# State-space long convolution, masking and a quantised gated feed-forward layer

A Trainium2 kernel in raw Bass, and a series of changes to it. Each change is traced through the code, then its result is given.

Raw engine programs on SP, DVE, Pool, ACT and PE build convolution filters, then convolve one tile per body while gate, up and down weights are quantised and turned in the same bodies, and finally run the feed-forward tiles. The asserts, the printed slices and the four filter banks of 16 heads fix L = 1024, B = 64, H = 64, FC = 22 and TILES = 32, hence GU_ITERS = 22, DOWN_FIRST = 23 and WEIGHT_ITERS = 31. Eight PSUM banks are shared: two for x, two for y, two for weights, banks[6] for ps_m and banks[7] for ps_i. ps_m carries both the per-tile maxima for DVE and, twice, the transposed weight scales for ACT. Only counted semaphores order the engines, and DMAs add 16 each.

## The inputs

The reference program's inputs, by name, type and shape:

~~~text
x: float32 [64, 64, 1024]
itok_B_78_3631: int32 [64]
L0_cond_log_dt: float32 [64]
L0_cond_C: float32 [64, 64, 2]
L0_cond_log_A_real: float32 [64, 64]
L0_cond_A_imag: float32 [64, 64]
L0_cond_D: float32 [64]
L0_ffn_w_gate: float32 [2752, 1024]
L0_ffn_w_up: float32 [2752, 1024]
L0_ffn_w_down: float32 [1024, 2752]
~~~

## The kernel

This version passes the check below. Parts that the changes do not touch are left out, as marked.

~~~python
import math
from contextlib import ExitStack
import concourse.bass as bass
from concourse import mybir
ALU = mybir.AluOpType
ACT = mybir.ActivationFunctionType
F32 = mybir.dt.float32
F32R = mybir.dt.float32r
BF16 = mybir.dt.bfloat16
I32 = mybir.dt.int32
X = mybir.AxisListType.X
P = 128
QMAX = 127.0
S_MIN = 1e-8
ROUND = 1.5 * 2.0**23
TURN_RAD = 6.283185
def split_dims(x_shape, gate_shape):
    B, H, L = x_shape
    F = gate_shape[0]
    return dict(
        B=B, H=H, L=L, F=F,
        C=L // P,
        TILES=B * H // P,
        FC=-(-F // P),
        KROW=L + P,
    )
def unit_slot(d, par, u):
    start = par * (2 * d["F"] - 2 * d["L"]) + u * d["L"]
    return slice(start, start + d["L"])
# ... lines 30 to 39 left out
def load_toeplitz(sp, k_rev, toep, t_loaded, i, par, hh, L, KROW):
    slot = 2 * par + hh
    src = bass.AP(tensor=k_rev.tensor, offset=(2 * i + hh) * KROW, ap=[[1, P], [1, L]])
    sp.dma_start(toep[:, slot, :], src).then_inc(t_loaded[slot], 16)
def load_rows(sp, x, x_bufs, x_loaded, i, par, B):
    for hh in range(2):
        sp.dma_start(x_bufs[par][hh * B:(hh + 1) * B, :],
                     x[:, bass.ds(2 * i + hh, 1), :].squeeze(1)).then_inc(x_loaded[par], 16)
def long_filters(nc, ctx, d, banks, log_dt, C, log_A_real, A_imag, D, lengths, k_rev, ident, ones, identb, rounder, mask, scratch,
                 x, w_gate, w_up, w_f32, toep, x_bufs, t_loaded, x_loaded, w_loaded):
    H, B, L, NC = d["H"], d["B"], d["L"], d["C"]
    N = log_A_real.shape[1]
    H2 = H // 2
    R = 32
    Q = L // R
# ... lines 55 to 57 left out
    def sb(shape, dt=F32):
        n = math.prod(shape[1:])
        view = scratch[0:shape[0], used[0]:used[0] + n]
        used[0] += n
        assert used[0] <= scratch.shape[1]
        view = view if dt == F32 else view.bitcast(dt)
        return view if len(shape) == 2 else view.rearrange("p (a b) -> p a b", a=shape[1])
    def sem(name):
        return ctx.enter_context(nc.semaphore(name))
# ... lines 67 to 90 left out
    HB = 512 // R
# ... lines 92 to 112 left out
    def over(k):
        return cols[:, k, :].unsqueeze(2).to_broadcast([P, H2, R])
    (A_RE, A, FRAC, RED, TURN, TANH, EM1, EXPA, RE, IM, SIN, COS, NORM, T0, CT_RE, CT_IM,
     W_RE, W_IM, N_IM, C0, C1, BB) = range(22)
    def s(k):
        return small[:, k, :]
    count = [0]
    reached = {}
    def on_sync(sp):
# ... lines 122 to 134 left out
        for b in range(len(ps_k)):
# ... lines 136 to 143 left out
            sp.dma_start(heads.rearrange("a (q r) -> q a r", r=R),
                         k_sb[:, b % 2, first:first + HB]).then_inc(k_stored, 16)
        sp.wait_ge(k_stored, 16 + 16 * len(ps_k))
    def on_vector(dve):
        def tick(ins):
            count[0] += 1
            ins.then_inc(dve_step, 1)
            dve.wait_ge(dve_step, count[0])
# ... lines 152 to 235 left out
    def on_gpsimd(pool):
        pool.memset(ident[:], 0.0).then_inc(const_step, 1)
        pool.memset(last_one[:], 0.0).then_inc(const_step, 1)
        pool.memset(d_rows[:], 0.0)
        pool.memset(zeros[:], 0.0)
# ... lines 241 to 250 left out
        pool.wait_ge(const_step, 3)
        pool.tensor_copy(identb[:], ident[:]).then_inc(consts_ready, 1)
        pool.wait_ge(loaded, 64)
        pool.wait_ge(dve_step, reached["real"])
# ... lines 255 to 278 left out
    def copy_filters(act, half):
        for b in (2 * half, 2 * half + 1):
            act.wait_ge(dve_step, reached["tables", half])
            act.wait_ge(k_done, b + 1)
            first = b // 2 * HB
            act.activation(k_sb[:, b % 2, first:first + HB, :], ps_k[b][:], ACT.Copy).then_inc(k_copied, 1)
    def on_tensor(pe):
        pe.wait_ge(consts_ready, 1)
        pe.wait_ge(dve_step, reached["small"])
        for k, src in enumerate((A, FRAC, CT_RE, CT_IM)):
            last = pe.transpose(ps_cols[:, k, :], s(src), ident[0:H2, 0:H2])
        last.then_inc(cols_done, 1)
        for b in range(len(ps_k)):
            hp, first = b % 2, b // 2 * HB
            pe.matmul(ps_k[b][:], last_one[:], d_rows[0:1, hp, first:first + HB, :], start=True, stop=False,
                      skip_group_check=True).then_inc(d_added, 1)
        make_filters(pe, 0)
    def make_filters(pe, half):
        first = half * HB
        pe.wait_ge(dve_step, reached["tables", half])
        pe.wait_ge(d_added, 2 * half + 2)
        last = [None, None]
        for j in range(HB):
            for hp in range(2):
                rows = slice(N * hp, N * hp + N)
                pe.matmul(ps_k[2 * half + hp][:, j, :], high_re[rows, first + j, :], cosine[rows, 1, first + j, :],
                          start=False, stop=False, skip_group_check=True)
            for hp in range(2):
                rows = slice(N * hp, N * hp + N)
                last[hp] = pe.matmul(ps_k[2 * half + hp][:, j, :], high_im[rows, first + j, :],
                                     sine[rows, 1, first + j, :], start=False, stop=True, skip_group_check=True)
        for hp in range(2):
            last[hp].then_inc(k_done, 1)
    return dict(sync=on_sync, vector=on_vector, gpsimd=on_gpsimd, scalar=on_scalar, tensor=on_tensor,
                copy_filters=copy_filters, make_filters=make_filters, k_copied=k_copied, k_stored=k_stored)
def convolve_and_pack(nc, ctx, d, banks, filters, x, w_gate, w_up, w_down, k_rev, xq_dram, s_dram, ident, ones, identb, rounder, mask,
                      wgu, wd, sx_all, w_f32, toep, u, tail, x_bufs, t_loaded, x_loaded, w_loaded):
    B, H, L, F, NC, TILES, FC, KROW = (d[k] for k in ("B", "H", "L", "F", "C", "TILES", "FC", "KROW"))
    GU_ITERS = FC
    DOWN_TILES = L // P
    DOWN_FIRST = GU_ITERS + 1
    WEIGHT_ITERS = DOWN_FIRST + DOWN_TILES
    GU_UNITS = 2 * GU_ITERS
    BATCHES = -(-FC // NC)
    assert WEIGHT_ITERS <= TILES and BATCHES == 3 and F % 64 == 0 and FC % 2 == 0
    def sb(name, shape, dt=F32):
        return ctx.enter_context(nc.sbuf_tensor(name, shape, dt))
    def sem(name):
        return ctx.enter_context(nc.semaphore(name))
    w_int = sb("w_int", [P, FC * P], BF16)
    w_inv = sb("w_inv", [P, 2, 2])
    w_max = sb("w_max", [P, 2])
    w_s = sb("w_s", [P, 2])
    s_cols = sb("s_cols", [P, GU_UNITS + DOWN_TILES])
    s_rows = sb("s_rows", [GU_UNITS + DOWN_TILES, P])
    y = tail[:, 0:2 * L].rearrange("p (k c h b) -> p k c h b", k=2, c=NC, h=2)
    xq = tail[:, 2 * L:2 * L + L // 2].bitcast(BF16).rearrange("p (c t) -> p c t", c=NC)
    y_max, diag = tail[:, 5 * L // 2:5 * L // 2 + P], tail[:, 5 * L // 2 + P:5 * L // 2 + 2 * P]
    t_max = sb("t_max", [P, 1])
    t_s = sb("t_s", [P, 1])
    t_inv = sb("t_inv", [P, 1])
    ps_x = banks[0:2]
    ps_y = [b[:].rearrange("p (c b) -> p c b", c=NC) for b in banks[2:4]]
    ps_w = [b[:].bitcast(BF16).rearrange("p (c t) -> p c t", c=NC) for b in banks[4:6]]
    ps_m, ps_i = (b[:, 0:P] for b in banks[6:8])
    k_copied, k_stored = filters["k_copied"], filters["k_stored"]
    down_loaded = [sem(f"down_loaded{j}") for j in range(2)]
    x_turned = sem("x_turned")
    u_done = sem("u_done")
    conv_done = sem("conv_done")
    y_masked = sem("y_masked")
    y_max_done = sem("y_max_done")
    max_turned = sem("max_turned")
    scale_step = sem("scale_step")
    diag_ready = sem("diag_ready")
    inv_spread = sem("inv_spread")
    y_scaled = sem("y_scaled")
    xq_ready = sem("xq_ready")
    xq_stored = sem("xq_stored")
    rows_loaded = sem("rows_loaded")
    scales_loaded = sem("scales_loaded")
    w_step = sem("w_step")
    w_inv_ready = sem("w_inv_ready")
    w_rounded = sem("w_rounded")
    w_int_ready = sem("w_int_ready")
    w_turned = sem("w_turned")
    w_placed = sem("w_placed")
    s_turned = sem("s_turned")
    s_copied = sem("s_copied")
    s_stored = sem("s_stored")
    def row_of(i):
        return min(P * i, F - P) if isinstance(i, int) else P * i
    stage = ["gu"]
    def gate_stage(i):
        return i < GU_ITERS if isinstance(i, int) else stage[0] == "gu"
    def has(i, end):
        return not isinstance(i, int) or i < end
    def slot(par, u):
        return unit_slot(d, par, u)
    def down_slot(par):
        return (par + DOWN_FIRST) % 2
    def down_half(par):
        return slice(down_slot(par) * F, (down_slot(par) + 1) * F)
    def down_stage(i):
        return DOWN_FIRST <= i < WEIGHT_ITERS if isinstance(i, int) else stage[0] == "down"
    def weight_turn(i):
        return i if gate_stage(i) else i - (DOWN_FIRST - GU_ITERS)
    def down_cols(k):
        return slice(k * L, min(F, (k + 1) * L))
    def turn_cols(k):
        return slice(k * L, min(FC * P, (k + 1) * L))
    def pieces(i, k):
        return 2 * i + k if gate_stage(i) else BATCHES * i + (GU_UNITS - BATCHES * DOWN_FIRST) + k
    def run(eng, body, between=lambda: None):
        body(0, 0)
        body(1, 1)
        stage[0] = "gu"
        with eng.Fori(2, GU_ITERS - 5, 2) as i:
            body(i, 0)
            body(i + 1, 1)
        for i in range(GU_ITERS - 4, DOWN_FIRST):
            body(i, i % 2)
        between()
        stage[0] = "down"
        with eng.Fori(DOWN_FIRST, WEIGHT_ITERS - 3, 2) as i:
            body(i, DOWN_FIRST % 2)
            body(i + 1, 1 - DOWN_FIRST % 2)
        for i in range(WEIGHT_ITERS - 2, TILES):
            body(i, i % 2)
    def on_sync(sp):
        def load_t(i, par, hh):
            load_toeplitz(sp, k_rev, toep, t_loaded, i, par, hh, L, KROW)
        def load_x(i, par):
            load_rows(sp, x, x_bufs, x_loaded, i, par, B)
        def load_gu(i, par, u):
            sp.dma_start(w_f32[:, slot(par, u)], (w_gate, w_up)[u][bass.ds(row_of(i), P), :]).then_inc(
                w_loaded[2 * par + u], 16)
        def load_down(i, par):
            sp.dma_start(w_f32[:, down_half(par)],
                         w_down[bass.ds((i - DOWN_FIRST) * P, P), :]).then_inc(down_loaded[down_slot(par)], 16)
        def body(i, par):
            if gate_stage(i):
                if has(i, GU_ITERS - 2):
                    sp.wait_ge(w_int_ready, pieces(i, 0) + 1)
                    load_gu(i + 2, par, 0)
            if has(i, TILES - 2):
                sp.wait_ge(x_turned, 2 * i + 2)
                load_x(i + 2, par)
                sp.wait_ge(conv_done, 2 * i + 1)
                load_t(i + 2, par, 0)
            if down_stage(i) and has(i, WEIGHT_ITERS - 2):
                sp.wait_ge(w_int_ready, pieces(i, BATCHES))
                load_down(i + 2, par)
            if gate_stage(i) and has(i, GU_ITERS - 2):
                sp.wait_ge(w_int_ready, pieces(i, 1) + 1)
                load_gu(i + 2, par, 1)
            if isinstance(i, int) and GU_ITERS - 2 <= i < GU_ITERS:
                first = DOWN_FIRST + i - (GU_ITERS - 2)
                sp.wait_ge(w_int_ready, pieces(i, 1) + 1)
                load_down(first, first % 2)
            if isinstance(i, int) and i == TILES - 2:
                sp.wait_ge(x_turned, 2 * i + 2)
                sp.wait_ge(xq_stored, 32)
                slots = tile_slots(x_bufs[0], NC)
                for k in range(2):
                    sp.dma_start(slots[:, k].rearrange("p c t -> p (c t)"),
                                 xq_dram[k:k + 1, :, :].squeeze(0)).then_inc(rows_loaded, 16)
                sp.wait_ge(w_int_ready, pieces(WEIGHT_ITERS - 1, BATCHES - 1) + 1)
                for g in range(2):
                    sp.dma_start(w_f32[:, g * F:(g + 1) * F],
                                 s_dram[g:g + 1, 0:F].to_broadcast([P, F])).then_inc(scales_loaded, 16)
            if isinstance(i, int) and i == TILES - 1:
                store_scales(1)
            if not isinstance(i, int) or i >= 1:
                store_xq(i - 1)
            if has(i, TILES - 2):
                sp.wait_ge(conv_done, 2 * i + 2)
                load_t(i + 2, par, 1)
            if isinstance(i, int) and i == TILES - 1:
                store_xq(i)
        def store_xq(i):
            sp.wait_ge(xq_ready, i + 1)
            sp.dma_start(xq_dram[bass.ds(i, 1), :, :].squeeze(0), xq[:].rearrange("p c t -> p (c t)")).then_inc(xq_stored, 16)
        def store_scales(part):
            sp.wait_ge(s_copied, part + 1)
            full = FC - 1
            if part == 0:
                for g in range(2):
                    sp.dma_start(s_dram[g, 0:full * P].rearrange("(t p) -> t p", p=P),
                                 s_rows[g * FC:g * FC + full, :]).then_inc(s_stored, 16)
                    sp.dma_start(s_dram[g, full * P:F].rearrange("(a p) -> a p", a=1),
                                 s_rows[g * FC + full:(g + 1) * FC, P - (F - full * P):P]).then_inc(s_stored, 16)
                sp.wait_ge(s_stored, 64)
            else:
                sp.dma_start(s_dram[2, 0:L].rearrange("(t p) -> t p", p=P),
                             s_rows[0:DOWN_TILES, :]).then_inc(s_stored, 16)
                sp.wait_ge(s_stored, 80)
        run(sp, body, lambda: store_scales(0))
# ... lines 477 to 479 left out
    def on_gpsimd(pool):
        def unround(i, par, k, turned):
            if gate_stage(i):
                pool.wait_ge(w_rounded, 2 * i + k + 1)
                src, out = w_f32[:, slot(par, k)][:, ::-1], w_int[:, k * L:(k + 1) * L]
            else:
                pool.wait_ge(w_rounded, i + GU_UNITS - DOWN_FIRST + 1)
                cols = down_cols(k)
                src, out = w_f32[:, down_half(par)][:, cols], w_int[:, cols]
            if turned is not None:
                pool.wait_ge(w_turned, turned)
            if not gate_stage(i) and k == BATCHES - 1:
                pool.tensor_tensor(w_int[:, F:FC * P], w_f32[:, down_half(par)][:, F - (FC * P - F):F],
# ... lines 493 to 496 left out
        def body(i, par):
            if gate_stage(i):
                unround(i, par, 1, pieces(i, 1) - 1 if not isinstance(i, int) or i >= 1 else None)
            elif down_stage(i):
                unround(i, par, 2, pieces(i, 0))
            if not gate_stage(i) and has(i, WEIGHT_ITERS - 1):
                unround(i + 1, 1 - par, 0, pieces(i, 0) + 1 if down_stage(i) else GU_UNITS)
            if gate_stage(i) and has(i, GU_ITERS - 1):
                unround(i + 1, 1 - par, 0, pieces(i, 0) + 1)
            if not gate_stage(i) and has(i, WEIGHT_ITERS - 1):
                unround(i + 1, 1 - par, 1, pieces(i, 1) + 1 if down_stage(i) else GU_UNITS)
        run(pool, body)
    def on_scalar(act):
        def take_u(i, par, k):
            half = slice(k * NC // 2, (k + 1) * NC // 2)
            act.wait_ge(x_turned, 2 * i + k + 1)
            if not isinstance(i, int) or i >= 2:
                act.wait_ge(conv_done, 2 * i - 2)
            act.activation(u[:, par, :, half, :], ps_x[k][:].rearrange("p (c h b) -> p h c b", h=2, b=B),
                           ACT.Copy).then_inc(u_done, 1)
        def round_gu(i, par, u):
            act.wait_ge(w_inv_ready, i + 1)
            cols = slot(par, u)
            act.activation(w_f32[:, cols], w_f32[:, cols], ACT.Copy, scale=w_inv[:, par, u:u + 1],
                           bias=ROUND).then_inc(w_rounded, 1)
        def round_down(i, par):
            act.wait_ge(w_inv_ready, weight_turn(i) + 1)
            cols = down_half(par)
            act.activation(w_f32[:, cols], w_f32[:, cols], ACT.Copy, scale=w_inv[:, par, 0:1],
                           bias=ROUND).then_inc(w_rounded, 1)
        def place_w(i, par, k):
            if isinstance(i, int) and i == 0 and k == 0:
                act.wait_ge(k_stored, 80)
            act.wait_ge(w_turned, pieces(i, k) + 1)
            if gate_stage(i):
                dst = wgu[:, :, bass.ds(row_of(i) + k * F, P)]
                act.activation(dst, ps_w[k][:], ACT.Copy).then_inc(w_placed, 1)
                return
            bank = ps_w[(BATCHES * down_slot(par) + k) % 2]
            cols = bass.ds((i - DOWN_FIRST) * P, P)
            whole = min(NC, FC - NC * k)
            act.activation(wd[:, NC * k:NC * k + whole, cols], bank[:, 0:whole, :], ACT.Copy).then_inc(w_placed, 1)
        for k in range(2):
            take_u(0, 0, k)
# ... lines 541 to 543 left out
        def body(i, par):
            if gate_stage(i):
                if not isinstance(i, int) or i >= 1:
                    place_w(i - 1, 1 - par, 1)
            elif isinstance(i, int) and i == GU_ITERS:
                place_w(i - 1, 1 - par, 1)
            if has(i, TILES - 1):
                take_u(i + 1, 1 - par, 0)
                take_u(i + 1, 1 - par, 1)
            if gate_stage(i):
                if has(i, GU_ITERS - 1):
                    round_gu(i + 1, 1 - par, 0)
            elif down_stage(i):
                place_w(i, par, 0)
                place_w(i, par, 1)
            if not gate_stage(i) and has(i, WEIGHT_ITERS - 1):
                round_down(i + 1, 1 - par)
            if gate_stage(i):
                place_w(i, par, 0)
            if gate_stage(i):
                if has(i, GU_ITERS - 1):
                    round_gu(i + 1, 1 - par, 1)
            elif down_stage(i):
                place_w(i, par, 2)
            if isinstance(i, int) and i == GU_ITERS:
                act.wait_ge(s_turned, 1)
                act.activation(s_rows[0:GU_UNITS, :], ps_m[0:GU_UNITS, :], ACT.Copy).then_inc(s_copied, 1)
            if isinstance(i, int) and i == WEIGHT_ITERS - 1:
                act.wait_ge(s_stored, 64)
                act.wait_ge(s_turned, 2)
                act.activation(s_rows[0:DOWN_TILES, :], ps_m[0:DOWN_TILES, :], ACT.Copy).then_inc(s_copied, 1)
        run(act, body)
    def on_vector(dve):
        def first_max(i, par):
            dve.wait_ge(w_loaded[2 * par], 8 * i - 8 * par + 16)
            dve.tensor_reduce(w_max[:, 0:1], w_f32[:, slot(par, 0)], X, ALU.max, apply_absolute_value=True)
        def scale_w(i, par):
            n = 2 if gate_stage(i) else 1
            if gate_stage(i):
                dve.wait_ge(w_loaded[2 * par + 1], 8 * i - 8 * par + 16)
                ins = dve.tensor_reduce(w_max[:, 1:2], w_f32[:, slot(par, 1)], X, ALU.max,
                                        apply_absolute_value=True)
            else:
                q = down_slot(par)
                dve.wait_ge(down_loaded[q], 8 * (i - DOWN_FIRST) - 8 * q + 16)
                ins = dve.tensor_reduce(w_max[:, 0:1], w_f32[:, down_half(par)], X, ALU.max,
                                        apply_absolute_value=True)
            ins.then_inc(w_step, 1)
            turn = weight_turn(i)
# ... lines 593 to 595 left out
            if not isinstance(i, int) or i >= 2:
                if gate_stage(i):
                    rounded = 2 * i - 2
                else:
                    rounded = GU_UNITS if isinstance(i, int) and i < DOWN_FIRST + 2 else i + GU_UNITS - DOWN_FIRST - 1
                dve.wait_ge(w_rounded, rounded)
            dve.reciprocal(w_inv[:, par, 0:n], w_s[:, 0:n]).then_inc(w_inv_ready, 1)
            if gate_stage(i):
                kept = s_cols[:, 0:GU_UNITS].rearrange("p (u t) -> p t u", u=2)[:, bass.ds(i, 1), :].squeeze(1)
            else:
                kept = s_cols[:, bass.ds(i + GU_UNITS - DOWN_FIRST, 1)]
            dve.tensor_copy(kept, w_s[:, 0:n]).then_inc(w_step, 1)
            dve.wait_ge(w_step, 3 * turn + 3)
        def mask_y(i, par, hh):
            if hh == 0 and (not isinstance(i, int) or i >= 2):
                dve.wait_ge(xq_ready, i - 1)
            dve.wait_ge(conv_done, 2 * i + hh + 1)
            dve.tensor_tensor(y[:, par, :, hh, :], ps_y[hh][:], mask[:], ALU.mult).then_inc(y_masked, 1)
        def scale_y(i):
            dve.wait_ge(max_turned, i + 1)
            dve.tensor_reduce(t_max[:], ps_m[:], X, ALU.max).then_inc(scale_step, 1)
            dve.wait_ge(scale_step, 4 * i + 1)
            dve.tensor_scalar(t_s[:], t_max[:], 1.0 / QMAX, S_MIN, ALU.mult, ALU.max).then_inc(scale_step, 1)
# ... lines 619 to 621 left out
            dve.wait_ge(scale_step, 4 * i + 4)
            dve.tensor_scalar(diag[:], ident[:], t_inv[:], None, ALU.mult).then_inc(diag_ready, 1)
        def max_y(i, par):
            dve.wait_ge(y_masked, 2 * i + 2)
            dve.tensor_reduce(y_max[:], y[:, par].rearrange("p c h b -> p (h b) c"), X, ALU.max,
                              apply_absolute_value=True).then_inc(y_max_done, 1)
# ... lines 628 to 638 left out
        def body(i, par):
            mask_y(i, par, 0)
            if not isinstance(i, int) or i >= 1:
                scale_y(i - 1)
            if gate_stage(i) and has(i, GU_ITERS - 1):
                scale_w(i + 1, 1 - par)
            mask_y(i, par, 1)
            last_one = isinstance(i, int) and i == TILES - 1
            if last_one:
                max_y(i, par)
            if not isinstance(i, int) or i >= 1:
                quantise_y(i - 1, 1 - par)
            if not last_one:
                max_y(i, par)
            if gate_stage(i) and has(i, GU_ITERS - 2):
                first_max(i + 2, par)
            elif not isinstance(i, int) or DOWN_FIRST - 2 <= i < WEIGHT_ITERS - 2:
                scale_w(i + 2, par)
        run(dve, body)
        return lambda: scale_y(TILES - 1), lambda: quantise_y(TILES - 1, (TILES - 1) % 2)
    def on_tensor(pe):
        def await_x(i, par):
            pe.wait_ge(x_loaded[par], 16 * i - 16 * par + 32)
        def turn_x(par, k):
            for c in range(NC // 2):
                first = (k * NC // 2 + c) * P
                last = pe.transpose(ps_x[k][:, c * P:(c + 1) * P], x_bufs[par][:, first:first + P], ident[:])
            last.then_inc(x_turned, 1)
        def convolve(i, par, hh):
# ... lines 668 to 680 left out
        def turn_w(i, par, k):
# ... lines 682 to 684 left out
                pe.wait_ge(w_placed, m - 1)
            if gate_stage(i):
                bank, start, stop = ps_w[k], k * L, (k + 1) * L
            else:
                cols = turn_cols(k)
                bank, start, stop = ps_w[(BATCHES * down_slot(par) + k) % 2], cols.start, cols.stop
            for c, f in enumerate(range(start, stop, P)):
                last = pe.transpose(bank[:, c, :], w_int[:, f:f + P], identb[:])
            last.then_inc(w_turned, 1)
        def turn_max(i):
            pe.wait_ge(y_max_done, i + 1)
            pe.transpose(ps_m[:], y_max[:], ident[:]).then_inc(max_turned, 1)
        def spread_inv(i):
            pe.wait_ge(diag_ready, i + 1)
            pe.matmul(ps_i[:], ones[:], diag[:], start=True, stop=True).then_inc(inv_spread, 1)
        def turn_scales(first, n, at, steps):
            pe.wait_ge(diag_ready, at)
            pe.wait_ge(w_step, steps)
            pe.transpose(ps_m[0:n, :], s_cols[:, first:first + n], ident[:]).then_inc(s_turned, 1)
        await_x(0, 0)
        for k in range(2):
            turn_x(0, k)
        filters["make_filters"](pe, 1)
        def body(i, par):
            last_one = isinstance(i, int) and i == TILES - 1
            for hh in range(2):
                convolve(i, par, hh)
                if isinstance(i, int) and i == 0 and hh == 0:
                    pe.wait_ge(k_copied, 4)
                if not last_one and hh == 0:
                    await_x(i + 1, 1 - par)
                    for k in range(2):
                        turn_x(1 - par, k)
                if gate_stage(i) or down_stage(i):
                    turn_w(i, par, hh if gate_stage(i) else 2 * hh)
                    if hh == 0 and not gate_stage(i):
                        turn_w(i, par, 1)
                if not isinstance(i, int) or i >= 1:
                    if hh == 0:
                        if isinstance(i, int) and i == TILES - 1:
                            pe.wait_ge(s_copied, 2)
                        elif down_stage(i):
                            pe.wait_ge(s_copied, 1)
                        turn_max(i - 1)
                    else:
                        spread_inv(i - 1)
            if isinstance(i, int) and i == GU_ITERS:
                turn_scales(0, GU_UNITS, i, 3 * GU_ITERS)
            if isinstance(i, int) and i == WEIGHT_ITERS - 1:
                turn_scales(GU_UNITS, DOWN_TILES, i, 3 * (GU_ITERS + DOWN_TILES))
        run(pe, body)
        return lambda: turn_max(TILES - 1), lambda: spread_inv(TILES - 1)
    return dict(sync=on_sync, vector=on_vector, gpsimd=on_gpsimd, scalar=on_scalar, tensor=on_tensor,
                w_int=w_int, conv_done=conv_done, y_masked=y_masked, w_placed=w_placed, rows_loaded=rows_loaded, scales_loaded=scales_loaded,
                w_pieces=GU_UNITS + BATCHES * DOWN_TILES)
def tile_slots(rows, chunks):
    return rows[:].bitcast(BF16).rearrange("p (s c t) -> p s c t", s=2, c=chunks)
def feed_forward(nc, ctx, d, banks, pack, chunk, tail, edge, x, out, xq_dram, s_dram, identb, rounder, wgu, wd, sx_all,
                 s_gate_up, rows):
    B, H, L, F, NC, TILES, FC = (d[k] for k in ("B", "H", "L", "F", "C", "TILES", "FC"))
    W = 512
    PAIRS = -(-F // W)
    HALVES = L // W
    assert PAIRS == 6 and HALVES == 2 and TILES % 2 == 0
    def piece(j):
        return slice(j * W, min(F, (j + 1) * W))
    def sb(name, shape, dt=F32):
        return ctx.enter_context(nc.sbuf_tensor(name, shape, dt))
    def sem(name):
        return ctx.enter_context(nc.semaphore(name))
    s_gate, s_up = s_gate_up[:, 0:F], s_gate_up[:, F:2 * F]
    h = chunk[:, 0:2 * F].rearrange("p (k f) -> p k f", k=2)
    s_down = (sb("s_down", [P, W]), edge)
    h_int = pack["w_int"]
    h_t = tail[:, 0:FC * P // 2].bitcast(BF16).rearrange("p (c r) -> p c r", c=FC)
    res = tail[:, FC * P // 2:FC * P // 2 + L]
    spare = [chunk[:, 2 * F + k * W:2 * F + (k + 1) * W] for k in range(3)]
    g_buf = spare[0:2]
    u_buf = (spare[2], sb("u_more", [P, W]))
    xq = tile_slots(rows, NC)
    h_max = sb("h_max", [P, 2, PAIRS])
    h_top = sb("h_top", [P, 1])
    h_s = sb("h_s", [P, 2])
    h_inv = sb("h_inv", [P, 2])
    ps_g = [banks[0], banks[4]]
    ps_u = [banks[1], banks[5]]
    ps_o = banks[2:4]
    s_down_loaded = sem("s_down_loaded")
    xq_loaded = [sem(f"xq_loaded{j}") for j in range(2)]
    res_loaded = sem("res_loaded")
    out_stored = sem("out_stored")
    gu_done = sem("gu_done")
    gu_scaled = sem("gu_scaled")
    silu_done = sem("silu_done")
# ... lines 779 to 783 left out
    h_int_ready = sem("h_int_ready")
    h_moved = sem("h_moved")
    last_moved = [sem(f"last_moved{j}") for j in range(PAIRS)]
    down_done = sem("down_done")
    down_scaled = sem("down_scaled")
    out_ready = sem("out_ready")
    def run(eng, body):
        body(0, 0)
        body(1, 1)
        with eng.Fori(2, TILES - 3, 2) as t:
            body(t, 0)
            body(t + 1, 1)
        for t in range(TILES - 2, TILES):
            body(t, t % 2)
    def later(t, n):
        return not isinstance(t, int) or t >= n
    def on_sync(sp):
        def load_xq(t, par):
            sp.dma_start(xq[:, par].rearrange("p c t -> p (c t)"), xq_dram[t, :, :]).then_inc(xq_loaded[par], 16)
        def load_res(t):
            for hh in range(2):
                sp.dma_start(res[hh * B:(hh + 1) * B, :], x[:, 2 * t + hh, :]).then_inc(res_loaded, 16)
        def store(t):
            sp.wait_ge(out_ready, HALVES * t + HALVES)
            for hh in range(2):
                sp.dma_start(out[:, 2 * t + hh, :], res[hh * B:(hh + 1) * B, :]).then_inc(out_stored, 16)
        def turn_h(t, j):
            c0, n = j * (W // P), min(W // P, FC - j * (W // P))
            sp.wait_ge(h_int_ready, PAIRS * t + j + 1)
            if j == 0 and later(t, 1):
                sp.wait_ge(down_done, HALVES * t)
            moved = last_moved[j] if isinstance(t, int) and t == TILES - 1 else h_moved
            sp.dma_start_transpose(h_t[:, c0:c0 + n, :], h_int[:, c0 * P:(c0 + n) * P]).then_inc(moved, 16)
        for o in range(HALVES):
            sp.dma_start(s_down[o][:], s_dram[2:3, o * W:(o + 1) * W].to_broadcast([P, W])).then_inc(s_down_loaded, 16)
        load_res(0)
        def body(t, par):
            if later(t, 1):
                for j in range(PAIRS):
                    turn_h(t - 1, j)
            if later(t, 2):
                store(t - 2)
                sp.wait_ge(out_stored, 32 * t - 32)
                load_res(t - 1)
            if not isinstance(t, int) or t + 2 < TILES:
                sp.wait_ge(gu_done, 2 * PAIRS * t + 2 * PAIRS)
                load_xq(t + 2, par)
        for t in range(TILES):
            body(t, t % 2)
        for j in range(PAIRS):
            turn_h(TILES - 1, j)
        for t in (TILES - 2, TILES - 1):
            store(t)
            sp.wait_ge(out_stored, 32 * t + 32)
            if t + 1 < TILES:
                load_res(t + 1)
    def on_tensor(pe, turn_last_max, spread_last_inv):
        def gate_up(t, par, j):
            cols = piece(j)
            n = cols.stop - cols.start
            for k, (bank, first) in enumerate(((ps_g[j % 2], 0), (ps_u[j % 2], F))):
                if later(t, 1) or j >= 2:
                    pe.wait_ge(gu_scaled, 2 * PAIRS * t + 2 * j + k - 3)
                for c in range(NC):
                    last = pe.matmul(bank[:, 0:n], xq[:, par, c, :],
                                     wgu[:, NC - 1 - c, first + cols.start:first + cols.stop],
                                     start=(c == 0), stop=(c == NC - 1))
                last.then_inc(gu_done, 1)
        def down(t):
            if not later(t, 1):
                pe.wait_ge(pack["y_masked"], 2 * TILES)
            last_one = isinstance(t, int) and t == TILES - 1
            if not last_one:
                pe.wait_ge(h_moved, 16 * PAIRS * t + 16 * PAIRS)
            edge = F - (FC - 1) * P
            for o in range(HALVES):
                if later(t, 1):
                    pe.wait_ge(out_ready, HALVES * t - HALVES + o + 1)
                for c in range(FC - 1):
                    if last_one and o == 0 and c % (W // P) == 0:
                        pe.wait_ge(last_moved[c // (W // P)], 16)
                    pe.matmul(ps_o[o][:], h_t[:, c, :], wd[:, c, o * W:(o + 1) * W], start=(c == 0), stop=False)
            for o in range(HALVES):
                rows = slice(o * edge, (o + 1) * edge)
                pe.matmul(ps_o[o][:], h_t[rows, FC - 1, :], wd[rows, FC - 1, o * W:(o + 1) * W],
                          start=False, stop=True).then_inc(down_done, 1)
        def body(t, par):
            if later(t, 2):
                pe.wait_ge(xq_loaded[par], 8 * t - 8 * par)
            if not later(t, 1):
                pe.wait_ge(pack["rows_loaded"], 32)
                pe.wait_ge(pack["w_placed"], pack["w_pieces"])
            for j in range(PAIRS):
                gate_up(t, par, j)
                if not later(t, 1) and j == 0:
                    turn_last_max()
                if not later(t, 1) and j == 1:
                    spread_last_inv()
            if later(t, 1):
                down(t - 1)
        run(pe, body)
        down(TILES - 1)
    def on_vector(dve, scale_last_y, quantise_last_y):
        def scale(t, j):
            cols = piece(j)
            n = cols.stop - cols.start
            sx = sx_all[:, bass.ds(t, 1)]
            for k, (bank, buf, s) in enumerate(((ps_g[j % 2], g_buf, s_gate), (ps_u[j % 2], u_buf, s_up))):
                dve.wait_ge(gu_done, 2 * PAIRS * t + 2 * j + k + 1)
                dve.scalar_tensor_tensor(out=buf[j % 2][:, 0:n], in0=bank[:, 0:n], scalar=sx, in1=s[:, cols],
                                         op0=ALU.mult, op1=ALU.mult).then_inc(gu_scaled, 1)
        def product(t, par, j):
            cols = piece(j)
            n = cols.stop - cols.start
            m = PAIRS * t + j
            dve.wait_ge(silu_done, m + 1)
            dve.wait_ge(gu_scaled, 2 * m + 2)
# ... lines 901 to 904 left out
        def scale_h(t, par):
            dve.wait_ge(h_maxed, PAIRS * t + PAIRS)
            dve.tensor_reduce(h_top[:], h_max[:, par, :], X, ALU.max).then_inc(h_scale, 1)
            dve.wait_ge(h_scale, 2 * t + 1)
            dve.tensor_scalar(h_s[:, par:par + 1], h_top[:], 1.0 / QMAX, S_MIN, ALU.mult, ALU.max).then_inc(h_scale, 1)
            dve.wait_ge(h_scale, 2 * t + 2)
            dve.reciprocal(h_inv[:, par:par + 1], h_s[:, par:par + 1]).then_inc(h_inv_ready, 1)
        def finish(t, par):
            dve.wait_ge(res_loaded, 32 * t + 32)
            for o in range(HALVES):
                cols = slice(o * W, (o + 1) * W)
                dve.wait_ge(down_done, HALVES * t + o + 1)
                dve.scalar_tensor_tensor(out=ps_o[o][:], in0=ps_o[o][:], scalar=h_s[:, par:par + 1], in1=s_down[o][:],
                                         op0=ALU.mult, op1=ALU.mult).then_inc(down_scaled, 1)
                dve.wait_ge(down_scaled, HALVES * t + o + 1)
                dve.tensor_tensor(res[:, cols], ps_o[o][:], res[:, cols], ALU.add).then_inc(out_ready, 1)
        def body(t, par):
            if not later(t, 1):
                dve.wait_ge(pack["scales_loaded"], 32)
            for j in range(PAIRS):
                scale(t, j)
                if not later(t, 1) and j == 0:
                    scale_last_y()
                if j >= 1:
                    product(t, par, j - 1)
                if not later(t, 1) and j == 1:
                    quantise_last_y()
                if j == 1 and later(t, 2):
                    finish(t - 2, par)
            product(t, par, PAIRS - 1)
            scale_h(t, par)
            if isinstance(t, int) and t == 1:
                dve.wait_ge(s_down_loaded, 32)
        run(dve, body)
        for j in range(PAIRS):
            m = PAIRS * (TILES - 1) + j
            dve.wait_ge(h_rounded, m + 1)
            dve.wait_ge(h_moved, 16 * PAIRS * (TILES - 1))
            if j == PAIRS - 1:
                dve.tensor_scalar(h_int[:, F:FC * P], h[:, 1, F - (FC * P - F):F], ROUND, None, ALU.subtract)
            dve.tensor_scalar(h_int[:, piece(j)], h[:, 1, piece(j)], ROUND, None, ALU.subtract).then_inc(h_int_ready, 1)
        finish(TILES - 2, 0)
        finish(TILES - 1, 1)
    def on_scalar(act):
        def silu(t, j):
            n = piece(j).stop - piece(j).start
            act.wait_ge(gu_scaled, 2 * PAIRS * t + 2 * j + 1)
            act.activation(g_buf[j % 2][:, 0:n], g_buf[j % 2][:, 0:n], ACT.Silu).then_inc(silu_done, 1)
        def round_h(t, par, j):
            cols = piece(j)
            if j == 0:
                act.wait_ge(h_inv_ready, t + 1)
            act.activation(h[:, par, cols], h[:, par, cols], ACT.Copy, scale=h_inv[:, par:par + 1],
                           bias=ROUND).then_inc(h_rounded, 1)
        def body(t, par):
            for j in range(PAIRS):
                if later(t, 1) and j < 3:
                    round_h(t - 1, 1 - par, 2 * j)
                    round_h(t - 1, 1 - par, 2 * j + 1)
                silu(t, j)
# ... lines 965 to 967 left out
    def on_gpsimd(pool):
        def unround(t, par, j):
            m = PAIRS * t + j
            pool.wait_ge(h_rounded, m + 1)
            if later(t, 1):
                pool.wait_ge(h_moved, 16 * PAIRS * t)
            n = piece(j).stop - piece(j).start
            if j == PAIRS - 1:
# ... lines 976 to 979 left out
        def body(t, par):
            if isinstance(t, int) and t == TILES - 1:
                return
            for j in range(PAIRS):
                unround(t, par, j)
        run(pool, body)
    return dict(sync=on_sync, vector=on_vector, gpsimd=on_gpsimd, scalar=on_scalar, tensor=on_tensor)
def build(nc, x, lengths, log_dt, C, log_A_real, A_imag, D, w_gate, w_up, w_down, out):
    d = split_dims(x.shape, w_gate.shape)
    k_rev = nc.dram_tensor("k_rev", [d["H"], d["KROW"]], F32).ap()
    xq_dram = nc.dram_tensor("xq_dram", [d["TILES"], P, d["L"]], BF16).ap()
    s_dram = nc.dram_tensor("s_dram", [3, d["F"]], F32).ap()
    with ExitStack() as ctx:
        def sb(name, shape, dt=F32):
            return ctx.enter_context(nc.sbuf_tensor(name, shape, dt))
# ... lines 995 to 1010 left out
        banks = [ctx.enter_context(nc.psum_tensor(f"bank{j}", [P, 512], F32)) for j in range(8)]
        t_loaded = [ctx.enter_context(nc.semaphore(f"t_loaded{j}")) for j in range(4)]
        x_loaded = [ctx.enter_context(nc.semaphore(f"x_loaded{j}")) for j in range(2)]
        w_loaded = [ctx.enter_context(nc.semaphore(f"w_loaded{j}")) for j in range(4)]
# ... lines 1015 to 1023 left out
        def _(sp):
            filters["sync"](sp)
            pack["sync"](sp)
            ffn["sync"](sp)
        @block.vector
        def _(dve):
            filters["vector"](dve)
            scale_last_y, quantise_last_y = pack["vector"](dve)
            ffn["vector"](dve, scale_last_y, quantise_last_y)
        @block.gpsimd
        def _(pool):
            filters["gpsimd"](pool)
            pack["gpsimd"](pool)
            ffn["gpsimd"](pool)
        @block.scalar
        def _(act):
            filters["scalar"](act)
            pack["scalar"](act)
            ffn["scalar"](act)
        @block.tensor
        def _(pe):
            filters["tensor"](pe)
            turn_last_max, spread_last_inv = pack["tensor"](pe)
            ffn["tensor"](pe, turn_last_max, spread_last_inv)
_INS = ["x", "itok_B_78_3631", "L0_cond_log_dt", "L0_cond_C", "L0_cond_log_A_real", "L0_cond_A_imag", "L0_cond_D",
        "L0_ffn_w_gate", "L0_ffn_w_up", "L0_ffn_w_down"]
def kernel(**inputs):
# ... lines 1051 to 1056 left out
    for name in _INS:
        a = _np.ascontiguousarray(inputs[name])
        arrays[f"in_{name}"] = a
        args.append(nc.dram_tensor(f"in_{name}", a.shape, _mybir.dt.from_np(a.dtype), kind="ExternalInput").ap())
    out = nc.dram_tensor("out_x", arrays["in_x"].shape, _mybir.dt.float32, kind="ExternalOutput").ap()
# ... lines 1062 to 1065 left out
~~~

## The check

Each version is built for the chip and then run in the instruction-level simulator with its race detector on. The run must end, and the outputs must be finite and agree with the reference within bounds. A version can fail by a data race (a PSUM bank conflict among them), a semaphore race, a deadlock, NaN or inf, wrong values, a read of memory that it has not written, or a refusal by the build. The simulator fills memory that was never written with NaN and refuses most reads of bytes that still belong to an earlier tile.

## Change 1, to the kernel above

~~~diff
--- before.py
+++ after.py
@@ -341,6 +341,7 @@
     ps_y = [b[:].rearrange("p (c b) -> p c b", c=NC) for b in banks[2:4]]
     ps_w = [b[:].bitcast(BF16).rearrange("p (c t) -> p c t", c=NC) for b in banks[4:6]]
     ps_m, ps_i = (b[:, 0:P] for b in banks[6:8])
+    ps_s = banks[6][:, P:2 * P]
     k_copied, k_stored = filters["k_copied"], filters["k_stored"]
     down_loaded = [sem(f"down_loaded{j}") for j in range(2)]
     x_turned = sem("x_turned")
@@ -567,11 +568,11 @@
                 place_w(i, par, 2)
             if isinstance(i, int) and i == GU_ITERS:
                 act.wait_ge(s_turned, 1)
-                act.activation(s_rows[0:GU_UNITS, :], ps_m[0:GU_UNITS, :], ACT.Copy).then_inc(s_copied, 1)
+                act.activation(s_rows[0:GU_UNITS, :], ps_s[0:GU_UNITS, :], ACT.Copy).then_inc(s_copied, 1)
             if isinstance(i, int) and i == WEIGHT_ITERS - 1:
                 act.wait_ge(s_stored, 64)
                 act.wait_ge(s_turned, 2)
-                act.activation(s_rows[0:DOWN_TILES, :], ps_m[0:DOWN_TILES, :], ACT.Copy).then_inc(s_copied, 1)
+                act.activation(s_rows[0:DOWN_TILES, :], ps_s[0:DOWN_TILES, :], ACT.Copy).then_inc(s_copied, 1)
         run(act, body)
     def on_vector(dve):
         def first_max(i, par):
@@ -700,7 +701,7 @@
         def turn_scales(first, n, at, steps):
             pe.wait_ge(diag_ready, at)
             pe.wait_ge(w_step, steps)
-            pe.transpose(ps_m[0:n, :], s_cols[:, first:first + n], ident[:]).then_inc(s_turned, 1)
+            pe.transpose(ps_s[0:n, :], s_cols[:, first:first + n], ident[:]).then_inc(s_turned, 1)
         await_x(0, 0)
         for k in range(2):
             turn_x(0, k)
@@ -731,6 +732,7 @@
             if isinstance(i, int) and i == GU_ITERS:
                 turn_scales(0, GU_UNITS, i, 3 * GU_ITERS)
             if isinstance(i, int) and i == WEIGHT_ITERS - 1:
+                pe.wait_ge(s_copied, 1)
                 turn_scales(GU_UNITS, DOWN_TILES, i, 3 * (GU_ITERS + DOWN_TILES))
         run(pe, body)
         return lambda: turn_max(TILES - 1), lambda: spread_inv(TILES - 1)
~~~

The scale transposes and their copies into s_rows move from ps_m to ps_s, another column range of banks[6], and the PE waits for s_copied at 1 before the second one. Two things are to be checked: whether every PE write to banks[6] is ordered against the ACT and DVE reads of ps_s and ps_m, and whether s_copied can reach 1 without progress from the waiting PE.

In convolve_and_pack the PE writes banks[6] by `turn_max` into ps_m and by `turn_scales` into ps_s. The Trainium skill (PSUM — Partial Sum Buffer) says two engines may not use one bank and quadrant at once, whatever the columns, so every pair needs an order. `turn_scales` waits for diag_ready at 22 in body(22) and 30 in body(30). scale_y posts it after `dve.wait_ge(scale_step, 4 * i + 1)`, so DVE has finished reading ps_m. ACT reads after s_turned. The next PE writes are turn_max(22), behind `pe.wait_ge(s_copied, 1)`, and turn_max(30) in body(31), behind `pe.wait_ge(s_copied, 2)`. Otherwise turn_max(i) waits for y_max_done at i + 1, posted after scale_y(i - 1). All pairs are ordered.

The added wait stands in body(30), and the PE already waits for the same count in body(23). ACT copies first in its body(22), after take_u(23), which needs x_turned 48 and conv_done 44, and after s_turned 1. PE body(22) and earlier bodies supply all three, and the w_turned 44 and w_inv_ready 23 that ACT's body(22) also asks need no later PE body. The wait holds up nothing.

Verdict: it passes the check.

Result: the version passed the check.

## Change 2, to the kernel above

~~~diff
--- before.py
+++ after.py
@@ -732,7 +732,8 @@
                 turn_scales(0, GU_UNITS, i, 3 * GU_ITERS)
             if isinstance(i, int) and i == WEIGHT_ITERS - 1:
                 turn_scales(GU_UNITS, DOWN_TILES, i, 3 * (GU_ITERS + DOWN_TILES))
-        run(pe, body)
+                pe.wait_ge(s_copied, 2)
+        run(pe, body, lambda: pe.wait_ge(s_copied, 1))
         return lambda: turn_max(TILES - 1), lambda: spread_inv(TILES - 1)
     return dict(sync=on_sync, vector=on_vector, gpsimd=on_gpsimd, scalar=on_scalar, tensor=on_tensor,
                 w_int=w_int, conv_done=conv_done, y_masked=y_masked, w_placed=w_placed, rows_loaded=rows_loaded, scales_loaded=scales_loaded,
@@ -757,6 +758,7 @@
     s_down = (sb("s_down", [P, W]), edge)
     h_int = pack["w_int"]
     h_t = tail[:, 0:FC * P // 2].bitcast(BF16).rearrange("p (c r) -> p c r", c=FC)
+    h_t_last = wgu[:, 0, 0:FC * P].rearrange("p (c r) -> p c r", c=FC)
     res = tail[:, FC * P // 2:FC * P // 2 + L]
     spare = [chunk[:, 2 * F + k * W:2 * F + (k + 1) * W] for k in range(3)]
     g_buf = spare[0:2]
@@ -810,10 +812,13 @@
         def turn_h(t, j):
             c0, n = j * (W // P), min(W // P, FC - j * (W // P))
             sp.wait_ge(h_int_ready, PAIRS * t + j + 1)
-            if j == 0 and later(t, 1):
+            last_one = isinstance(t, int) and t == TILES - 1
+            if last_one:
+                sp.wait_ge(gu_done, 2 * PAIRS * TILES)
+            elif j == 0 and later(t, 1):
                 sp.wait_ge(down_done, HALVES * t)
-            moved = last_moved[j] if isinstance(t, int) and t == TILES - 1 else h_moved
-            sp.dma_start_transpose(h_t[:, c0:c0 + n, :], h_int[:, c0 * P:(c0 + n) * P]).then_inc(moved, 16)
+            into, moved = (h_t_last, last_moved[j]) if last_one else (h_t, h_moved)
+            sp.dma_start_transpose(into[:, c0:c0 + n, :], h_int[:, c0 * P:(c0 + n) * P]).then_inc(moved, 16)
         for o in range(HALVES):
             sp.dma_start(s_down[o][:], s_dram[2:3, o * W:(o + 1) * W].to_broadcast([P, W])).then_inc(s_down_loaded, 16)
         load_res(0)
@@ -853,6 +858,7 @@
             if not later(t, 1):
                 pe.wait_ge(pack["y_masked"], 2 * TILES)
             last_one = isinstance(t, int) and t == TILES - 1
+            turned = h_t_last if last_one else h_t
             if not last_one:
                 pe.wait_ge(h_moved, 16 * PAIRS * t + 16 * PAIRS)
             edge = F - (FC - 1) * P
@@ -862,10 +868,10 @@
                 for c in range(FC - 1):
                     if last_one and o == 0 and c % (W // P) == 0:
                         pe.wait_ge(last_moved[c // (W // P)], 16)
-                    pe.matmul(ps_o[o][:], h_t[:, c, :], wd[:, c, o * W:(o + 1) * W], start=(c == 0), stop=False)
+                    pe.matmul(ps_o[o][:], turned[:, c, :], wd[:, c, o * W:(o + 1) * W], start=(c == 0), stop=False)
             for o in range(HALVES):
                 rows = slice(o * edge, (o + 1) * edge)
-                pe.matmul(ps_o[o][:], h_t[rows, FC - 1, :], wd[rows, FC - 1, o * W:(o + 1) * W],
+                pe.matmul(ps_o[o][:], turned[rows, FC - 1, :], wd[rows, FC - 1, o * W:(o + 1) * W],
                           start=False, stop=True).then_inc(down_done, 1)
         def body(t, par):
             if later(t, 2):
~~~

The last tile's transposed h_int goes into h_t_last, a view of wgu, after a wait on gu_done, and the PE gains two waits on s_copied. Two things are to be checked: whether every gate_up read of wgu has finished before turn_h writes h_t_last, and whether s_copied can reach 1 and 2 while the PE stands at the added waits.

`gate_up` reads wgu as the moving operand and adds one to gu_done per j and k, on the last of eight matmuls: 2 * 6 * 32 = 384 in all. Each `turn_h` of the last tile waits `sp.wait_ge(gu_done, 2 * PAIRS * TILES)`, which is 384. The Trainium skill (TensorE: Matmul & The Clock Gate) states that matmuls complete in program order, so every read of wgu is over. PE body(31) issues gate_up(31) ahead of down(30) and down(31), so the count needs no last transpose. down(31) waits last_moved[0] to last_moved[5] at c = 0, 4, up to 20 before reading h_t_last. The dropped down_done wait guarded h_t, which this tile leaves alone.

Between the stages the PE has finished body(22): x_turned is 48, conv_done 46, w_turned 44. ACT's body(22) asks 48, 44 and 44, then w_inv_ready 23, which DVE's body(21) posts ahead of the diag_ready 22 that the PE has passed, and s_turned 1, already sent, so it copies. After body(30), w_turned is 68 and s_turned 2; ACT also needs s_stored 64, which SP's four DMAs give after the first copy. Both counts arrive.

Verdict: it passes the check.

Result: the version passed the check.

## Change 3, to the kernel above

~~~diff
--- before.py
+++ after.py
@@ -732,7 +732,8 @@
                 turn_scales(0, GU_UNITS, i, 3 * GU_ITERS)
             if isinstance(i, int) and i == WEIGHT_ITERS - 1:
                 turn_scales(GU_UNITS, DOWN_TILES, i, 3 * (GU_ITERS + DOWN_TILES))
-        run(pe, body)
+                pe.wait_ge(s_copied, 2)
+        run(pe, body, lambda: pe.wait_ge(s_copied, 1))
         return lambda: turn_max(TILES - 1), lambda: spread_inv(TILES - 1)
     return dict(sync=on_sync, vector=on_vector, gpsimd=on_gpsimd, scalar=on_scalar, tensor=on_tensor,
                 w_int=w_int, conv_done=conv_done, y_masked=y_masked, w_placed=w_placed, rows_loaded=rows_loaded, scales_loaded=scales_loaded,
~~~

The PE now waits for s_copied at 1 between the two stages of run, and for s_copied at 2 right after the second turn_scales. Two things are to be checked: whether ACT can reach its first copy into s_rows with the PE held between the stages, and whether the second copy, which also waits for s_stored at 64, can finish with the PE held there.

ACT's first copy closes its body(22). Before it, place_w(21) at k = 1 asks w_turned 44, take_u(23) asks x_turned 47 and 48 with conv_done 44, and round_down(23) asks w_inv_ready 23. The PE turned piece 43 in body(21) and x tile 23 in body(22). w_inv_ready 23 comes from DVE's scale_w(23) in body(21), fed by SP's load_down(23) in body(20). s_turned 1 is sent at the end of PE body(22), ahead of the new wait. Nothing on the list needs PE body(23), so s_copied reaches 1.

At the second wait the PE has finished body(30). ACT's body(30) asks x_turned 64, conv_done 60, w_turned 68 and s_turned 2, all sent. It also asks s_stored 64: SP sends four DMAs of 16 in store_scales(0) after its body(22), whose waits are conv_done 46, x_turned 46 and xq_ready 22. diag_ready 30 followed mask_y(30, par, 0), which waited for xq_ready 29, so SP passes. The second copy runs and s_copied reaches 2.

Verdict: it passes the check.

Result: the version passed the check.
